# A change to a kernel

A Trainium2 kernel in raw Bass. Each change is traced through the code before it is run; then its result is given, and at the end why.

## The inputs

From the reference program:

~~~python
kernel_name = 'mk_perceiver_d1_seqx_r4_2d76fa'
~~~

The reference program's inputs, by name, type and shape:

~~~text
x: float32 [64, 32, 256]
ctx_1024: float32 [64, 257, 256]
L0_xattn_w_q: float32 [256, 1024]
L0_xattn_w_k: float32 [256, 1024]
L0_xattn_w_v: float32 [256, 1024]
L0_xattn_w_o: float32 [1024, 256]
L0_attn_Wq: float32 [256, 256]
L0_attn_Wk: float32 [256, 256]
L0_attn_Wv: float32 [256, 256]
L0_attn_Wo: float32 [256, 256]
L0_attn_bo: float32 [256]
L0_ffn_w_gate: float32 [704, 256]
L0_ffn_w_up: float32 [704, 256]
L0_ffn_w_down: float32 [256, 704]
~~~

## The kernel

This version passes the check below. Parts that the changes do not touch are left out, as marked.

~~~python
from contextlib import ExitStack
import concourse.bass as bass
from concourse import mybir
P = 128
ALU = mybir.AluOpType
ACT = mybir.ActivationFunctionType
F32 = mybir.dt.float32
U32 = mybir.dt.uint32
AX_X = mybir.AxisListType.X
LN_EPS = 1e-5
MASK_ADD = -10000.0
NEG_HUGE = -3.0e38
# ... lines 13 to 16 left out
QBLK = 16
class Chain:
    def __init__(self, eng, sem, per_tile):
        self.eng, self.sem, self.per_tile = eng, sem, per_tile
    def begin(self, tile):
        self.base, self.n = tile * self.per_tile, 0
    def __call__(self, ins):
        self.n += 1
        assert self.n <= self.per_tile
        ins.then_inc(self.sem, 1)
        self.eng.wait_ge(self.sem, self.base + self.n)
    def end(self):
        assert self.n == self.per_tile, (self.n, self.per_tile)
def perceiver_layer(nc, x, ctx_1024, xw_q, xw_k, xw_v, xw_o, sw_q, sw_k, sw_v, sw_o, sb_o,
                    w_gate, w_up, w_down, out):
    B, SQ, D = x.shape
    SK = ctx_1024.shape[1]
    XI = xw_q.shape[1]
    F = w_gate.shape[0]
    H = 16
    XD, SD = XI // H, D // H
    N = B * SQ
    T = N // P
    BT = P // SQ
    KD = D // P
    XP = XI // P
    FC = -(-F // P)
    FR = F - (FC - 1) * P
    NB, FB = D // QBLK, F // QBLK
# ... lines 46 to 49 left out
    with ExitStack() as ctx:
        def sb(name, shape, dt=F32):
            return ctx.enter_context(nc.sbuf_tensor(name, shape, dt))
        def sem(name):
            return ctx.enter_context(nc.semaphore(name))
        bank = [ctx.enter_context(nc.psum_tensor(f"bank{i}", [P, 512], F32)) for i in range(4)]
        bank45 = ctx.enter_context(nc.psum_tensor("bank45", [P, 2, 512], F32))
# ... lines 57 to 60 left out
        ident = sb("ident", [P, P])
# ... lines 62 to 67 left out
        wgT = sb("wgT", [P, KD, F])
        wuT = sb("wuT", [P, KD, F])
        wdT = sb("wdT", [P, FC, D])
        neg_half = sb("neg_half", [P, T])
# ... lines 72 to 74 left out
        xall = sb("xall", [P, T, D])
        NBLK = 2 * FC * NB + KD * FB
        WB = -(-NBLK // T)
        WS = WB * QBLK
        w_raw = sb("w_raw", [P, T * WS])
        needs_all_keys = sb("needs_all_keys", [P, 1], mybir.dt.int32)
        w_gate_at, w_up_at, w_down_at = 0, FC * D, 2 * FC * D
        SLAB = BT * SK * D // P
        with ExitStack() as st1:
            def psb(name, shape, dt=F32):
                return st1.enter_context(nc.sbuf_tensor("x_" + name, shape, dt))
            crows = psb("first_keys", [P, T, D])
            stats, mv = psb("ln_stats", [P, T, 6]), psb("ln_mv", [P, T, 2])
            ve, rstd = psb("ln_ve", [P, T]), psb("ln_rstd", [P, T])
# ... lines 89 to 136 left out
            with nc.Block() as block:
                @block.sync
                def _(sp):
# ... lines 140 to 144 left out
                    def load_weight(dst, w, done):
                        sp.dma_start(dst[:], w.rearrange("(c p) n -> p c n", p=P)).then_inc(done, 16)
# ... lines 147 to 153 left out
                    for at, w in ((w_gate_at, w_gate), (w_up_at, w_up)):
                        dst = w_raw[:, at:at + FC * D].rearrange("p (c d) -> p c d", c=FC)
                        sp.dma_start(dst[:, 0:FC - 1, :],
                                     w[0:(FC - 1) * P, :].rearrange("(c p) d -> p c d", p=P)).then_inc(s_w, 16)
                        sp.dma_start(dst[0:FR, FC - 1, :], w[(FC - 1) * P:F, :]).then_inc(s_w, 16)
                    sp.dma_start(w_raw[:, w_down_at:w_down_at + KD * F].rearrange("p (c f) -> p c f", c=KD),
                                 w_down.rearrange("(c p) f -> p c f", p=P)).then_inc(s_w, 16)
                    for dst, w in ((swq, sw_q), (swk, sw_k), (swv, sw_v), (swo, sw_o)):
                        sp.dma_start(dst[:], w.rearrange("(c p) n -> p c n", p=P)).then_inc(s_load, 16)
# ... lines 163 to 169 left out
                def _(pool):
                    def masks():
# ... lines 172 to 174 left out
                        for g in range(HG):
                            rows = slice(g * SQ, (g + 1) * SQ)
# ... lines 177 to 181 left out
                        pool.sem_inc(s_const_ready, 1)
                    def blanks():
# ... lines 184 to 186 left out
                        nc.gpsimd.memset(w_raw[:], 0.0).then_inc(s_zeroed, 1)
# ... lines 188 to 190 left out
                        for g in range(HG):
                            rows = slice(g * SQ, (g + 1) * SQ)
# ... lines 193 to 205 left out
                    for part, (t0, t1) in enumerate(((0, T0), (T0, T))):
                        pool.wait_ge(s_ve, part + 1)
                        nc.gpsimd.tensor_tensor(rstd[:, t0:t1], ve[:, t0:t1], neg_half[:, t0:t1],
                                                ALU.pow).then_inc(s_rstd, 1)
# ... lines 210 to 215 left out
                    pool.sem_inc(s_topsall, 1)
                @block.tensor
                def _(pe):
# ... lines 219 to 251 left out
                    def project_v(t):
                        for half in range(2):
                            for k in range(KD):
                                last = nc.tensor.matmul(bank45[:, half, :], xcT[:, KD + k, :],
                                                        xwv[:, k, half * 512:(half + 1) * 512],
                                                        start=(k == 0), stop=(k == KD - 1))
                        last.then_inc(s_v, 1)
# ... lines 259 to 308 left out
                def _(act):
                    def turned(src):
                        return src.rearrange("p (k n) -> p k n", n=P)
                    def copy_xc(t):
                        act.wait_ge(s_t, t + 1)
                        nc.scalar.copy(xcT[:], turned(bank[1][:])).then_inc(s_tc, 1)
                    def copy_q(t):
                        act.wait_ge(s_q, t + 1)
                        nc.scalar.copy(qT[:].rearrange("p (a j) n -> p a (j n)", a=2), bank67[:]).then_inc(s_qc, 1)
# ... lines 318 to 320 left out
                    def copy_v(t):
                        act.wait_ge(s_v, t + 1)
                        nc.scalar.copy(v[:].rearrange("p (a n) -> p a n", a=2), bank45[:]).then_inc(s_vc, 1)
                    def copy_o(t):
                        act.wait_ge(s_o, t + 1)
                        nc.scalar.copy(oT[:].rearrange("p (a j) n -> p a (j n)", a=2), bank45[:]).then_inc(s_oc, 1)
# ... lines 327 to 339 left out
                def _(dve):
                    def tile_of(buf, t):
                        return buf[:, bass.ds(t, 1), :].rearrange("p o d -> p (o d)")
                    def normalise(t):
                        nc.vector.tensor_scalar(xn[:], tile_of(xall, t), mv[:, bass.ds(t, 1), 0:1].rearrange(
                            "p o e -> p (o e)"), rstd[:, bass.ds(t, 1)], ALU.subtract, ALU.mult)
                        nc.vector.tensor_copy(c_now[:], tile_of(crows, t)).then_inc(s_xn, 1)
                    def spread_k(t):
                        dve.wait_ge(s_k, t + 1)
                        for a in range(2):
                            for i in range(2):
                                rows = slice(i * XD, (i + 1) * XD)
                                last = nc.vector.tensor_copy(
                                    kb[rows, 4 * a:4 * a + 4, :, i, :].rearrange("p j b k -> p (j b) k"),
                                    bank[2 + a][rows, :].rearrange("p (n k) -> p n k", k=SQ))
                        last.then_inc(s_kc, 1)
                    def softmax_shift(t):
# ... lines 357 to 362 left out
                        nc.vector.tensor_tensor(pr[:], pr[:], pm[:].unsqueeze(2).to_broadcast([P, H, SQ]),
                                                ALU.subtract).then_inc(s_sh, 1)
# ... lines 365 to 372 left out
                    def softmax_divide(t):
# ... lines 374 to 378 left out
                        for b in range(BT):
                            rows = slice(b * SQ, (b + 1) * SQ)
                            step(nc.vector.transpose(pT[rows, :, rows], pr[rows, :, :]))
                        dve.sem_inc(s_p, 1)
# ... lines 383 to 390 left out
                    def add_residual(t):
                        dve.wait_ge(s_y, t + 1)
                        nc.vector.tensor_tensor(tile_of(xall, t), bank[1][:, 0:D], tile_of(xall, t),
                                                ALU.add).then_inc(s_x1, 1)
                    dve.sem_inc(s_x1, 1)
                    dve.sem_inc(s_slu, 1)
# ... lines 397 to 399 left out
                    for part, (t0, t1) in enumerate(((0, T0), (T0, T))):
# ... lines 401 to 408 left out
                        dve.sem_inc(s_ve, 1)
# ... lines 410 to 452 left out
                    dve.sem_inc(s_reach, 1)
# ... lines 454 to 456 left out
                    dve.sem_inc(s_tops, 1)
                    dve.wait_ge(s_topsall, 1)
                    fin(nc.vector.tensor_scalar(twice[:], tops_all[:, 0:1], tops_all[:, 1:2], 2.0 * XD ** -0.5,
                                                 ALU.mult, ALU.mult))
# ... lines 461 to 496 stand in the diff
            xnT = psb("xnT_all", [P, KD, N])
            stats = psb("ln_stats", [P, T, 6])
            mv = psb("ln_mv", [P, T, 2])
            ve = psb("ln_ve", [P, T])
# ... lines 501 to 550 left out
            with nc.Block() as block:
                @block.sync
                def _(sp):
                    with failed(sp):
                        sp.dma_start(xall[:], x_dram).then_inc(s_xl, 16)
                        sp.sem_inc(s_yd, 16)
                        with sp.Fori(0, B) as b:
# ... lines 558 to 565 left out
                            sp.dma_start(y_scratch[bass.ds(b * SQ, SQ), :], y[:]).then_inc(s_yd, 16)
# ... lines 567 to 570 left out
                def _(pool):
                    with failed(pool):
                        pool.wait_ge(s_ve, 1)
                        nc.gpsimd.tensor_tensor(rstd[:], ve[:], neg_half[:], ALU.pow).then_inc(s_rstd, 1)
                @block.tensor
                def _(pe):
                    with failed(pe):
# ... lines 578 to 586 left out
                        pe.sem_inc(s_ct, 1)
# ... lines 588 to 656 left out
                def _(act):
                    with failed(act):
# ... lines 659 to 663 left out
                        act.sem_inc(s_kvc, 1)
                        act.sem_inc(s_yc, 1)
                        with act.Fori(0, B) as b:
                            act.wait_ge(s_ct, b + 2)
                            nc.scalar.copy(ctxT[:], keys[:, :, 0:SK]).then_inc(s_cc, 1)
                            for n in range(NKV):
                                act.wait_ge(s_kv, b * NKV + n + 1)
                                if n < XP:
                                    nc.scalar.copy(kT[:, n, :], bank45[:, n % 2, 0:SK]).then_inc(s_kvc, 1)
# ... lines 673 to 692 left out
                            nc.scalar.copy(y[:], bank67[0:SQ, 1, 0:D]).then_inc(s_yc, 1)
                @block.vector
                def _(dve):
                    with failed(dve):
# ... lines 697 to 705 left out
                        nc.vector.tensor_scalar(ve[:], mv[:, :, 1], LN_EPS, None, ALU.add).then_inc(s_ve, 1)
                        dve.wait_ge(s_rstd, 1)
                        for t in range(T):
                            if t >= 2:
                                dve.wait_ge(s_xt, t - 1)
                            nc.vector.tensor_scalar(xn[:, t % 2, :], xall[:, t, :], mv[:, t, 0:1], rstd[:, t:t + 1],
                                                    ALU.subtract, ALU.mult).then_inc(s_xn, 1)
# ... lines 713 to 716 left out
                        with dve.Fori(0, B) as b:
                            step.begin(b)
                            dve.wait_ge(s_q, b + 1)
                            for half in range(2):
                                rows = slice(half * XD, (half + 1) * XD)
                                nc.vector.tensor_copy(
                                    qz[rows, :, :].rearrange("p (j o) q -> p o j q", o=2)[:, half],
                                    bank[0][rows, 0:XP * SQ].rearrange("p (j q) -> p j q", j=XP)).then_inc(s_qc, 1)
                            for g in range(G):
# ... lines 726 to 735 left out
                                dve.sem_inc(s_p, 1)
                            step.end()
                        dve.wait_ge(s_yl, 16)
                        nc.vector.tensor_tensor(xall[:].rearrange("p t d -> p (t d)"),
                                                xall[:].rearrange("p t d -> p (t d)"),
                                                xnT[:].rearrange("p k n -> p (k n)"), ALU.add).then_inc(s_x1, 1)
                        dve.wait_ge(s_x1, 1)
# ... lines 743 to 750 stand in the diff
            a_kb = psb("a_kblocks", [P, KD, BT, HT, SQ])
            a_v = psb("a_v", [P, D])
            a_s = psb("a_s", [P, H, SQ])
            a_sT = psb("a_sT", [P, H, SQ])
            a_m = psb("a_m", [P, H])
            a_sum = psb("a_sum", [P, H])
            a_inv = psb("a_inv", [P, H])
            a_pT = psb("a_pT", [P, H, P])
# ... lines 759 to 761 left out
            f_stats, f_mv, f_ve, f_rstd = psb("f_stats", [P, 6]), psb("f_mv", [P, 4]), psb("f_ve", [P, 1]), \
                psb("f_rstd", [P, 1])
            f_xn = psb("f_xn", [P, D])
            f_pow = psb("f_pow", [P, F])
            f_amax, f_scale, f_inv = psb("f_amax", [P, FB]), psb("f_scale", [P, FB]), psb("f_inv", [P, FB])
            f_xq = psb("f_xq", [P, D])
            f_xqT = psb("f_xqT", [P, KD, P])
            f_th = psb("f_tanh", [P, F])
            f_h = psb("f_h", [P, F])
            f_hn = psb("f_hn", [P, F])
            f_hq = psb("f_hq", [P, F])
# ... lines 773 to 779 stand in the diff
            s_a_qk, s_a_qc, s_a_kb1 = sem("a_q_k1_projected"), sem("a_qT_ready"), sem("a_kblocks1_ready")
            s_a_v, s_a_vc = sem("a_v_projected"), sem("a_v_ready")
            s_a_s, s_a_sh, s_a_e = sem("a_scores"), sem("a_shifted"), sem("a_exp_ready")
            s_a_st, s_a_pd, s_a_pa = sem("a_exp_turned"), sem("a_probsT_dve_ready"), sem("a_probsT_act_ready")
            s_a_o, s_a_oc = sem("a_out"), sem("a_out_ready")
            s_a_ot, s_a_otc = sem("a_out_turned"), sem("a_outT_ready")
            s_a_y, s_a_res, s_x2 = sem("a_y_projected"), sem("a_residual_ready"), sem("x2_ready")
            s_f_ve, s_f_rstd = sem("f_var_ready"), sem("f_rstd_ready")
            s_f_xq, s_f_xt, s_f_xc = sem("f_xq_ready"), sem("f_xq_turned"), sem("f_xqT_ready")
# ... lines 789 to 804 stand in the diff
                    sp.sem_inc(s_stored, 16)
                    with sp.Fori(0, T) as t:
                        sp.wait_ge(s_f_out, t + 1)
                        sp.dma_start(out_dram[:, bass.ds(t, 1), :].rearrange("p o d -> p (o d)"),
                                     f_out[:]).then_inc(s_stored, 16)
                    sp.wait_ge(s_stored, 16 * T + 16)
                @block.gpsimd
                def _(pool):
                    def root(ve, rstd, ready, done, t):
                        pool.wait_ge(ready, t + 1)
                        nc.gpsimd.tensor_tensor(rstd[:], ve[:], neg_half[:, 0:1], ALU.pow).then_inc(done, 1)
                    def residual(t):
# ... lines 817 to 827 stand in the diff
                    steps(pool, step)
                @block.tensor
                def _(pe):
                    pe.wait_ge(s_clear, 2)
# ... lines 832 to 842 left out
                    def turn_h(t):
                        pe.wait_ge(s_f_hq, t + 1)
                        for c in range(FC):
                            m = P if c < FC - 1 else FR
                            last = nc.tensor.transpose(bank45[0:m, c // 4, (c % 4) * P:(c % 4 + 1) * P],
                                                       f_hq[:, c * P:c * P + m], ident[:])
                        last.then_inc(s_f_ht, 1)
                    def turn_xn(t):
                        pe.wait_ge(s_n_xn, t + 1)
                        for k in range(KD):
                            last = nc.tensor.transpose(bank[0][:, k * P:(k + 1) * P], n_xn[:, k * P:(k + 1) * P],
                                                       ident[:])
                        last.then_inc(s_n_xt, 1)
                    def down_product(t, shifted):
                        pe.wait_ge(s_f_hc, t + 1)
                        if shifted is not None:
                            pe.wait_ge(s_a_sh, shifted)
                        for c in range(FC):
                            last = nc.tensor.matmul(bank[2][:, 0:D], f_hqT[:, c, :], wdT[:, c, :],
                                                    start=(c == 0), stop=(c == FC - 1))
                        last.then_inc(s_f_d, 1)
                    def turn_xq(t, copied):
                        pe.wait_ge(s_a_vc, copied)
                        pe.wait_ge(s_f_xq, t + 1)
                        for k in range(KD):
                            last = nc.tensor.transpose(bank67[:, 1, k * P:(k + 1) * P], f_xq[:, k * P:(k + 1) * P],
                                                       ident[:])
                        last.then_inc(s_f_xt, 1)
                    def gate_up(t):
                        pe.wait_ge(s_f_xc, t + 1)
                        for w, dst, done in ((wgT, bank45, s_f_g), (wuT, bank67, s_f_u)):
                            for k in range(KD):
                                for c0, c1 in ((0, 512), (512, F)):
                                    last = nc.tensor.matmul(dst[:, c0 // 512, 0:c1 - c0], f_xqT[:, k, :],
                                                            w[:, k, c0:c1], start=(k == 0), stop=(k == KD - 1))
                            last.then_inc(done, 1)
                    def values(t):
                        pe.wait_ge(s_a_vc, t + 1)
                        pe.wait_ge(s_a_pd, t + 1)
                        pe.wait_ge(s_a_pa, t + 1)
                        for h in range(H):
                            last = nc.tensor.matmul(bank[1][:, h * SD:(h + 1) * SD], a_pT[:, h, :],
                                                    a_v[:, h * SD:(h + 1) * SD], start=True, stop=True)
                        last.then_inc(s_a_o, 1)
                    def project_qk(t, added):
                        pe.wait_ge(s_n_xc, t + 1)
                        if added is not None:
                            pe.wait_ge(s_f_out, added)
                        for w, j, dst in ((swk, 0, bank[2][:, 0:P]), (swq, 0, bank[3][:, 0:P]),
                                          (swq, 1, bank[3][:, P:2 * P]), (swk, 1, bank[3][:, 2 * P:3 * P])):
                            for k in range(KD):
                                last = nc.tensor.matmul(dst, w[:, k, j * P:(j + 1) * P], n_xnT[:, k, :],
                                                        start=(k == 0), stop=(k == KD - 1))
                            if w is swk:
                                last.then_inc(s_a_qk if j else s_a_k0, 1)
                    def project_v(t, hidden):
                        if hidden is not None:
                            pe.wait_ge(s_f_h, hidden)
                        for k in range(KD):
                            last = nc.tensor.matmul(bank67[:, 1, D:2 * D], n_xnT[:, k, :], swv[:, k, :],
                                                    start=(k == 0), stop=(k == KD - 1))
                        last.then_inc(s_a_v, 1)
                    def turn_o(t):
                        pe.wait_ge(s_a_oc, t + 1)
                        for k in range(KD):
                            last = nc.tensor.transpose(bank[0][:, k * P:(k + 1) * P], a_o[:, k * P:(k + 1) * P],
                                                       ident[:])
                        last.then_inc(s_a_ot, 1)
                    def output(t):
                        pe.wait_ge(s_a_otc, t + 1)
                        for k in range(KD):
# ... lines 914 to 940 stand in the diff
                @block.scalar
                def _(act):
                    act.wait_ge(s_clear, 2)
                    def turned(src, n):
                        return src.rearrange("p (k n) -> p k n", n=P)[:, 0:n, :]
                    def copy_h(t):
                        act.wait_ge(s_f_ht, t + 1)
                        src = bank45[:].rearrange("p a (c n) -> p (a c) n", n=P)
                        nc.scalar.copy(f_hqT[0:FR, FC - 1, :], src[0:FR, FC - 1, :])
                        nc.scalar.copy(f_hqT[:, 0:FC - 1, :], src[:, 0:FC - 1, :]).then_inc(s_f_hc, 1)
                    def copy_xn(t):
                        act.wait_ge(s_n_xt, t + 1)
                        nc.scalar.copy(n_xnT[:], turned(bank[0][:, :], KD)).then_inc(s_n_xc, 1)
                    def exp(t):
                        act.wait_ge(s_a_sh, t + 1)
                        nc.scalar.activation(a_s[:], a_s[:], ACT.Exp).then_inc(s_a_e, 1)
                    def copy_xq(t):
                        act.wait_ge(s_f_xt, t + 1)
                        nc.scalar.copy(f_xqT[:], turned(bank67[:, 1, :], KD)).then_inc(s_f_xc, 1)
                    def scatter(t):
                        act.wait_ge(s_a_st, t + 1)
                        for b in (2, 3):
                            rows = slice(b * SQ, (b + 1) * SQ)
                            last = nc.scalar.copy(a_pT[rows, :, rows], a_sT[rows, :, :])
                        last.then_inc(s_a_pa, 1)
                    def tanh(t):
                        act.wait_ge(s_f_g, t + 1)
                        nc.scalar.activation(f_th[:], bank45[:].rearrange("p a n -> p (a n)")[:, 0:F], ACT.Tanh,
                                             scale=0.5).then_inc(s_f_th, 1)
                    def copy_qk(t):
                        act.wait_ge(s_a_qk, t + 1)
                        nc.scalar.copy(a_qT[:], turned(bank[3][:, :], KD)).then_inc(s_a_qc, 1)
# ... lines 973 to 976 left out
                        last.then_inc(s_a_kb1, 1)
                    def copy_v(t):
                        act.wait_ge(s_a_v, t + 1)
                        nc.scalar.copy(a_v[:], bank67[:, 1, D:2 * D]).then_inc(s_a_vc, 1)
# ... lines 981 to 999 stand in the diff
                            copy_oT(t)
                        if project:
                            copy_v(t + 1)
# ... lines 1003 to 1024 stand in the diff
                        a_step(nc.vector.scalar_tensor_tensor(
                            out=a_s[:], in0=bank[2][:].rearrange("p (h k) -> p h k", h=H), scalar=D ** -0.5,
                            in1=causal[:].unsqueeze(1).to_broadcast([P, H, SQ]), op0=ALU.mult, op1=ALU.add))
# ... lines 1028 to 1044 stand in the diff
                        a_step(nc.vector.tensor_reduce(a_sum[:], a_s[:], AX_X, ALU.add))
                        dve.wait_ge(s_a_st, t + 1)
                        for b in (0, 1):
                            rows = slice(b * SQ, (b + 1) * SQ)
                            last = nc.vector.tensor_copy(a_pT[rows, :, rows], a_sT[rows, :, :])
                        last.then_inc(s_a_pd, 1)
                        a_step(nc.vector.reciprocal(a_inv[:], a_sum[:]))
                    def add_out(t):
                        dve.wait_ge(s_f_d, t + 1)
# ... lines 1054 to 1059 stand in the diff
                            in1=bank45[:].rearrange("p a n -> p (a n)")[:, 0:F], op0=ALU.add, op1=ALU.mult))
                        dve.wait_ge(s_f_u, t + 1)
                        nc.vector.scalar_tensor_tensor(
                            out=f_h[:], in0=f_h[:], scalar=0.5,
                            in1=bank67[:].rearrange("p a n -> p (a n)")[:, 0:F], op0=ALU.mult,
                            op1=ALU.mult).then_inc(s_f_h, 1)
                    def divide(t):
                        dve.wait_ge(s_a_o, t + 1)
                        nc.vector.tensor_tensor(a_o[:].rearrange("p (h d) -> p h d", h=H),
                                                bank[1][:, 0:D].rearrange("p (h d) -> p h d", h=H),
                                                a_inv[:].unsqueeze(2).to_broadcast([P, H, SD]),
                                                ALU.mult).then_inc(s_a_oc, 1)
                    def scale_h(t):
                        dve.wait_ge(s_f_h, t + 1)
                        scale_blocks(nc, f_step, blocks(f_h[:]), blocks(f_hn[:]), f_amax[:], f_scale[:], f_inv[:], FB)
                    def spread_k(t):
                        dve.wait_ge(s_a_k0, t + 1)
                        nc.vector.tensor_tensor(
                            a_kb[:, 0],
                            bank[2][:, 0:P].rearrange("p (b k) -> p b k", b=BT).unsqueeze(2)
                            .to_broadcast([P, BT, HT, SQ]),
                            head_rows[:].unsqueeze(1).unsqueeze(3).to_broadcast([P, BT, HT, SQ]),
                            ALU.mult).then_inc(s_a_kb0, 1)
                    def add_y(t):
                        dve.wait_ge(s_a_y, t + 1)
                        dve.wait_ge(s_a_res, t + 1)
                        a_step(nc.vector.tensor_tensor(tile_of(t), bank[1][:, 0:D], a_res[:], ALU.add))
                        dve.sem_inc(s_x2, 1)
                        a_step.end()
# ... lines 1089 to 1122 stand in the diff
    nc.vector.tensor_scalar(mv[:, 0:1], stats[:, 1:2], stats[:, 4:5], 0.5, ALU.add, ALU.mult)
    nc.vector.tensor_scalar(mv[:, 1:2], stats[:, 1:2], stats[:, 4:5], 0.5, ALU.subtract, ALU.mult)
    step(nc.vector.tensor_scalar(mv[:, 2:3], stats[:, 2:3], stats[:, 5:6], 1.0 / n, ALU.add, ALU.mult))
    step(nc.vector.scalar_tensor_tensor(out=mv[:, 3:4], in0=mv[:, 1:2], scalar=mv[:, 1:2], in1=mv[:, 2:3],
                                        op0=ALU.mult, op1=ALU.add))
def scale_blocks(nc, step, w, xn, amax, scale, inv, nb):
    step(nc.vector.tensor_reduce(amax, w, AX_X, ALU.max, apply_absolute_value=True))
    step(nc.vector.tensor_scalar(scale, amax, 1.0 / 6.0, 1e-12, ALU.mult, ALU.max))
    step(nc.vector.reciprocal(inv, scale))
    step(nc.vector.tensor_tensor(xn, w, inv.unsqueeze(2).to_broadcast([P, nb, QBLK]), ALU.mult))
def round_blocks(nc, step, xn, p2, scale, nb, out, done):
    flat = xn.rearrange("p n e -> p (n e)")
    step(nc.vector.tensor_scalar(p2.bitcast(U32), flat.bitcast(U32), EXPONENT_BITS, None, ALU.bitwise_and))
    step(nc.vector.tensor_scalar(p2, p2, 1.0, ROUND_MAGIC, ALU.max, ALU.mult))
    step(nc.vector.scalar_tensor_tensor(out=flat, in0=flat, scalar=BELOW_ONE, in1=p2, op0=ALU.mult, op1=ALU.add))
    step(nc.vector.tensor_tensor(flat, flat, p2, ALU.subtract))
    nc.vector.tensor_tensor(out, xn, scale.unsqueeze(2).to_broadcast([P, nb, QBLK]), ALU.mult).then_inc(done, 1)
# ... lines 1140 to 1142 left out
def kernel(**inputs):
# ... lines 1144 to 1149 left out
    for name in _INS:
        a = _np.ascontiguousarray(inputs[name])
        arrays[f"in_{name}_dram"] = a
        args.append(nc.dram_tensor(f"in_{name}_dram", a.shape, _mybir.dt.from_np(a.dtype), kind="ExternalInput").ap())
    for i, (shape, dtype) in enumerate(_OUTS):
        dt = _mybir.dt.from_np(_np.dtype(dtype))
        args.append(nc.dram_tensor(f"out_{i}_dram", shape, dt, kind="ExternalOutput").ap())
# ... lines 1157 to 1160 left out
~~~

## The check

Each version is built for the chip and then run in the instruction-level simulator with its race detector on. The run must end, and the outputs must be finite and agree with the reference within bounds. A version can fail by a data race, a semaphore race, a deadlock, NaN or inf, wrong values, a read of memory that it has not written, or a refusal by the build. The simulator fills memory that was never written with NaN and refuses most reads of bytes that still belong to an earlier tile. The race detector takes semaphore waits and drains, with what follows from them, as order. Queue order serves between TensorE's matmuls and transposes, except in the row-tile case below; on another engine it does not order a compute instruction's write after an earlier compute instruction's read, whatever the distance. It also counts as data races, when nothing orders them, two engines on one PSUM bank and 32-partition quadrant, reads included; two matmuls from different row tiles of one tiling mode into one bank and quadrant; and two Pool instructions in which different Q7 cores both read or both write the same 16 partitions, the cores being counted from each operand's start partition. A wait on an engine's compute instruction covers its earlier compute instructions. Most reads of SBUF or PSUM bytes last written under another tensor's name are refused, padding included.

## Change 1, to the kernel above

~~~diff
--- before.py
+++ after.py
@@ -461,36 +461,6 @@
                     fin(nc.vector.tensor_scalar(needs_all_keys[:], twice[:], SCORE_ROOM, 0.0, ALU.is_le,
                                                  ALU.is_equal))
                     fin.end()
-            s_wt, s_wtc = sem("weights_turned"), sem("weights_copied")
-            groups = []
-            for at, dst in ((w_gate_at, wgT), (w_up_at, wuT)):
-                for k in range(KD):
-                    for c0, c1 in ((0, 4), (4, FC)):
-                        n = min(c1 * P, F) - c0 * P
-                        groups.append(([(at + c * D + k * P, P, min(P, F - c * P), (c - c0) * P)
-                                        for c in range(c0, c1)], P, n, dst[:, k, c0 * P:c0 * P + n]))
-            for c0 in range(0, FC, 2):
-                for rows, cs in ((P, [c for c in (c0, c0 + 1) if F - c * P >= P]),
-                                 (FR, [c for c in (c0, c0 + 1) if F - c * P < P])):
-                    if cs:
-                        groups.append(([(w_down_at + k * F + c * P, rows, P, (i * KD + k) * P)
-                                        for i, c in enumerate(cs) for k in range(KD)], rows, len(cs) * D,
-                                       wdT[0:rows, cs[0]:cs[-1] + 1, :].rearrange("p c d -> p (c d)")))
-            with nc.Block() as block:
-                @block.tensor
-                def _(pe):
-                    for n, (parts, rows, width, dst) in enumerate(groups):
-                        if n >= 4:
-                            pe.wait_ge(s_wtc, n - 3)
-                        for src, m, r, col in parts:
-                            last = nc.tensor.transpose(bank[n % 4][0:m, col:col + r], w_raw[0:r, src:src + m],
-                                                       ident[0:r, 0:r])
-                        last.then_inc(s_wt, 1)
-                @block.scalar
-                def _(act):
-                    for n, (parts, rows, width, dst) in enumerate(groups):
-                        act.wait_ge(s_wt, n + 1)
-                        nc.scalar.copy(dst, bank[n % 4][0:rows, 0:width]).then_inc(s_wtc, 1)
         with ExitStack() as st1:
             def psb(name, shape, dt=F32):
                 return st1.enter_context(nc.sbuf_tensor("g_" + name, shape, dt))
@@ -743,8 +713,8 @@
         with ExitStack() as st2:
             def psb(name, shape, dt=F32):
                 return st2.enter_context(nc.sbuf_tensor(name, shape, dt))
-            n_stats, n_mv, n_ve, n_rstd = psb("n_stats", [P, 6]), psb("n_mv", [P, 4]), psb("n_ve", [P, 1]), \
-                psb("n_rstd", [P, 1])
+            n_stats, n_mv, n_ve, n_rstd = psb("n_stats", [P, T, 6]), psb("n_mv", [P, T, 2]), psb("n_ve", [P, T]), \
+                psb("n_rstd", [P, T])
             n_xn = psb("n_xn", [P, D])
             n_xnT = psb("n_xnT", [P, KD, P])
             a_qT = psb("a_qT", [P, KD, P])
@@ -773,7 +743,8 @@
             f_hqT = psb("f_hqT", [P, FC, P])
             f_out = psb("f_out", [P, D])
             s_clear = sem("pads_cleared")
-            s_n, s_a, s_f = sem("n_dve_steps"), sem("a_dve_steps"), sem("f_dve_steps")
+            s_n, s_a = sem("n_dve_steps"), sem("a_dve_steps")
+            s_fx, s_f = sem("x_dve_steps"), sem("f_dve_steps")
             s_n_ve, s_n_rstd, s_n_xn = sem("n_var_ready"), sem("n_rstd_ready"), sem("n_xn_ready")
             s_n_xt, s_n_xc = sem("n_xn_turned"), sem("n_xnT_ready")
             s_a_k0, s_a_kb0 = sem("a_k0_projected"), sem("a_kblocks0_ready")
@@ -789,16 +760,65 @@
             s_f_g, s_f_u, s_f_th, s_f_h = sem("f_gate"), sem("f_up"), sem("f_tanh_ready"), sem("f_hidden_ready")
             s_f_hq, s_f_ht, s_f_hc = sem("f_hq_ready"), sem("f_hq_turned"), sem("f_hqT_ready")
             s_f_d, s_f_out, s_stored = sem("f_down"), sem("f_out_ready"), sem("out_stored")
-            N_STEPS, A_STEPS, F_STEPS = 3, 5, 3 + 1 + 8 + 1 + 8
+            A_STEPS, X_STEPS, F_STEPS = 5, 3 + 1 + 8, 1 + 8
             def steps(eng, step):
-                step(-1, False, True, False, False)
-                step(0, True, True, False, False)
-                step(1, True, True, True, False)
-                with eng.Fori(2, T - 1) as t:
-                    step(t, True, True, True, True)
-                step(T - 1, True, False, True, True)
-                step(T, False, False, True, True)
-                step(T + 1, False, False, False, True)
+                for t in range(-1, 3):
+                    step(t, True, t >= 0, t >= 1, t >= 2, False)
+                with eng.Fori(3, T - 1) as t:
+                    step(t, True, True, True, True, True)
+                for t in range(T - 1, T + 3):
+                    step(t, False, t < T, t <= T, t <= T + 1, True)
+            s_wt, s_wtc = sem("weights_turned"), sem("weights_copied")
+            groups = []
+            for at, dst in ((w_gate_at, wgT), (w_up_at, wuT)):
+                for k in range(KD):
+                    for c0, c1 in ((0, 4), (4, FC)):
+                        n = min(c1 * P, F) - c0 * P
+                        groups.append(([(at + c * D + k * P, P, min(P, F - c * P), (c - c0) * P)
+                                        for c in range(c0, c1)], P, n, dst[:, k, c0 * P:c0 * P + n]))
+            for c0 in range(0, FC, 2):
+                for rows, cs in ((P, [c for c in (c0, c0 + 1) if F - c * P >= P]),
+                                 (FR, [c for c in (c0, c0 + 1) if F - c * P < P])):
+                    if cs:
+                        groups.append(([(w_down_at + k * F + c * P, rows, P, (i * KD + k) * P)
+                                        for i, c in enumerate(cs) for k in range(KD)], rows, len(cs) * D,
+                                       wdT[0:rows, cs[0]:cs[-1] + 1, :].rearrange("p c d -> p (c d)")))
+            with nc.Block() as block:
+                @block.tensor
+                def _(pe):
+                    for n, (parts, rows, width, dst) in enumerate(groups):
+                        if n >= 4:
+                            pe.wait_ge(s_wtc, n - 3)
+                        for src, m, r, col in parts:
+                            last = nc.tensor.transpose(bank[n % 4][0:m, col:col + r], w_raw[0:r, src:src + m],
+                                                       ident[0:r, 0:r])
+                        last.then_inc(s_wt, 1)
+                @block.scalar
+                def _(act):
+                    for n, (parts, rows, width, dst) in enumerate(groups):
+                        act.wait_ge(s_wt, n + 1)
+                        nc.scalar.copy(dst, bank[n % 4][0:rows, 0:width]).then_inc(s_wtc, 1)
+                @block.vector
+                def _(dve):
+                    step = Chain(dve, s_n, 3)
+                    step.begin(0)
+                    for t in range(T):
+                        last = nc.vector.bn_stats(n_stats[:, t, :], xall[:, t, :])
+                    step(last)
+                    for t in range(T):
+                        last = nc.vector.bn_aggr(n_mv[:, t, :], n_stats[:, t, :])
+                    step(last)
+                    step(nc.vector.tensor_scalar(n_ve[:], n_mv[:, :, 1], LN_EPS, None, ALU.add))
+                    dve.sem_inc(s_n_ve, 1)
+                    dve.wait_ge(s_n_rstd, 1)
+                    nc.vector.tensor_scalar(n_xn[:], xall[:, 0, :], n_mv[:, 0, 0:1], n_rstd[:, 0:1], ALU.subtract,
+                                            ALU.mult).then_inc(s_n_xn, 1)
+                @block.gpsimd
+                def _(pool):
+                    nc.gpsimd.memset(a_pT[:], 0.0).then_inc(s_clear, 1)
+                    nc.gpsimd.memset(f_hqT[:], 0.0).then_inc(s_clear, 1)
+                    pool.wait_ge(s_n_ve, 1)
+                    nc.gpsimd.tensor_tensor(n_rstd[:], n_ve[:], neg_half[:], ALU.pow).then_inc(s_n_rstd, 1)
             with nc.Block() as block:
                 @block.sync
                 def _(sp):
@@ -817,11 +837,9 @@
                         pool.wait_ge(s_a_sh, t + 1)
                         nc.gpsimd.tensor_tensor(a_res[:], xall[:, bass.ds(t, 1), :].rearrange("p o d -> p (o d)"),
                                                 bo_rows[:], ALU.add).then_inc(s_a_res, 1)
-                    def step(t, attend, project, gate, down):
-                        if gate:
+                    def step(t, project, attend, norm, gate, down):
+                        if norm:
                             root(f_ve, f_rstd, s_f_ve, s_f_rstd, t - 1)
-                        if project:
-                            root(n_ve, n_rstd, s_n_ve, s_n_rstd, t + 1)
                         if attend:
                             pool.wait_ge(s_clear, 2)
                             residual(t)
@@ -914,27 +932,27 @@
                             last = nc.tensor.matmul(bank[1][:, 0:D], a_oT[:, k, :], swo[:, k, :],
                                                     start=(k == 0), stop=(k == KD - 1))
                         last.then_inc(s_a_y, 1)
-                    def step(t, attend, project, gate, down):
+                    def step(t, project, attend, norm, gate, down):
+                        if gate:
+                            turn_xq(t - 2, t + 1 if attend else T)
                         if attend:
                             scores(t)
-                        if down:
-                            turn_h(t - 2)
                         if project:
                             turn_xn(t + 1)
                         if down:
-                            down_product(t - 2, t + 1 if attend else None)
+                            turn_h(t - 3)
                         if gate:
-                            turn_xq(t - 1, t + 1 if attend else T)
-                            gate_up(t - 1)
+                            gate_up(t - 2)
+                        if down:
+                            down_product(t - 3, t + 1 if attend else None)
+                        if project:
+                            project_qk(t + 1, t - 2 if down else None)
                         if attend:
                             pe.wait_ge(s_x2, t + 1)
                             values(t)
-                        if project:
-                            project_qk(t + 1, t - 1 if down else None)
-                        if attend:
                             turn_o(t)
                         if project:
-                            project_v(t + 1, t if gate else None)
+                            project_v(t + 1, t - 1 if gate else None)
                         if attend:
                             output(t)
                     steps(pe, step)
@@ -981,19 +999,19 @@
                     def copy_oT(t):
                         act.wait_ge(s_a_ot, t + 1)
                         nc.scalar.copy(a_oT[:], turned(bank[0][:, :], KD)).then_inc(s_a_otc, 1)
-                    def step(t, attend, project, gate, down):
-                        if down:
-                            copy_h(t - 2)
+                    def step(t, project, attend, norm, gate, down):
+                        if gate:
+                            copy_xq(t - 2)
                         if project:
                             copy_xn(t + 1)
+                        if down:
+                            copy_h(t - 3)
                         if attend:
                             exp(t)
                         if gate:
-                            copy_xq(t - 1)
+                            tanh(t - 2)
                         if attend:
                             scatter(t)
-                        if gate:
-                            tanh(t - 1)
                         if project:
                             copy_qk(t + 1)
                         if attend:
@@ -1003,22 +1021,19 @@
                     steps(act, step)
                 @block.vector
                 def _(dve):
-                    nc.vector.memset(a_pT[:], 0.0).then_inc(s_clear, 1)
-                    nc.vector.memset(f_hqT[:], 0.0).then_inc(s_clear, 1)
                     dve.sem_inc(s_x2, 1)
-                    dve.wait_ge(s_clear, 2)
-                    n_step = Chain(dve, s_n, N_STEPS)
                     a_step = Chain(dve, s_a, A_STEPS)
+                    x_step = Chain(dve, s_fx, X_STEPS)
                     f_step = Chain(dve, s_f, F_STEPS)
                     def tile_of(t):
                         return xall[:, bass.ds(t, 1), :].rearrange("p o d -> p (o d)")
                     def blocks(a):
                         return a.rearrange("p (n e) -> p n e", e=QBLK)
-                    def statistics(t, chain, stats, mv, ve, done):
-                        chain.begin(t)
-                        chain(nc.vector.bn_stats(stats[:], tile_of(t)))
-                        variance(nc, chain, stats, mv)
-                        nc.vector.tensor_scalar(ve[:], mv[:, 3:4], LN_EPS, None, ALU.add).then_inc(done, 1)
+                    def statistics(t):
+                        x_step.begin(t)
+                        x_step(nc.vector.bn_stats(f_stats[:], tile_of(t)))
+                        variance(nc, x_step, f_stats, f_mv)
+                        nc.vector.tensor_scalar(f_ve[:], f_mv[:, 3:4], LN_EPS, None, ALU.add).then_inc(s_f_ve, 1)
                     def shift(t):
                         a_step.begin(t)
                         dve.wait_ge(s_a_s, t + 1)
@@ -1028,17 +1043,20 @@
                         a_step(nc.vector.tensor_reduce(a_m[:], a_s[:], AX_X, ALU.max))
                         nc.vector.tensor_tensor(a_s[:], a_s[:], a_m[:].unsqueeze(2).to_broadcast([P, H, SQ]),
                                                 ALU.subtract).then_inc(s_a_sh, 1)
-                    def normalise_f(t):
+                    def normalise_f(t, turned):
                         dve.wait_ge(s_f_rstd, t + 1)
-                        f_step(nc.vector.tensor_scalar(f_xn[:], tile_of(t), f_mv[:, 0:1], f_rstd[:], ALU.subtract,
+                        x_step(nc.vector.tensor_scalar(f_xn[:], tile_of(t), f_mv[:, 0:1], f_rstd[:], ALU.subtract,
                                                        ALU.mult))
                         xv = blocks(f_xn[:])
-                        scale_blocks(nc, f_step, xv, xv, f_amax[:, 0:NB], f_scale[:, 0:NB], f_inv[:, 0:NB], NB)
-                        round_blocks(nc, f_step, xv, f_pow[:, 0:D], f_scale[:, 0:NB], NB, blocks(f_xq[:]), s_f_xq)
+                        scale_blocks(nc, x_step, xv, xv, f_amax[:, 0:NB], f_scale[:, 0:NB], f_inv[:, 0:NB], NB)
+                        if turned is not None:
+                            dve.wait_ge(s_f_xt, turned)
+                        round_blocks(nc, x_step, xv, f_pow[:, 0:D], f_scale[:, 0:NB], NB, blocks(f_xq[:]), s_f_xq)
+                        x_step.end()
                     def normalise_n(t):
-                        dve.wait_ge(s_n_rstd, t + 1)
-                        nc.vector.tensor_scalar(n_xn[:], tile_of(t), n_mv[:, 0:1], n_rstd[:], ALU.subtract,
-                                                ALU.mult).then_inc(s_n_xn, 1)
+                        nc.vector.tensor_scalar(n_xn[:], tile_of(t),
+                                                n_mv[:, bass.ds(t, 1), 0:1].rearrange("p o e -> p (o e)"),
+                                                n_rstd[:, bass.ds(t, 1)], ALU.subtract, ALU.mult).then_inc(s_n_xn, 1)
                     def sums(t):
                         dve.wait_ge(s_a_e, t + 1)
                         nc.vector.transpose(a_sT[:], a_s[:]).then_inc(s_a_st, 1)
@@ -1054,6 +1072,7 @@
                         dve.wait_ge(s_stored, 16 * t + 16)
                         nc.vector.tensor_tensor(f_out[:], bank[2][:, 0:D], tile_of(t), ALU.add).then_inc(s_f_out, 1)
                     def hidden(t):
+                        f_step.begin(t)
                         dve.wait_ge(s_f_th, t + 1)
                         f_step(nc.vector.scalar_tensor_tensor(
                             out=f_h[:], in0=f_th[:], scalar=1.0,
@@ -1089,34 +1108,30 @@
                     def round_h(t):
                         round_blocks(nc, f_step, blocks(f_hn[:]), f_pow[:], f_scale[:], FB, blocks(f_hq[:]), s_f_hq)
                         f_step.end()
-                    def step(t, attend, project, gate, down):
+                    def step(t, project, attend, norm, gate, down):
+                        if project and attend:
+                            normalise_n(t + 1)
+                        if norm:
+                            statistics(t - 1)
                         if attend:
                             shift(t)
-                        if gate:
-                            statistics(t - 1, f_step, f_stats, f_mv, f_ve, s_f_ve)
-                        if project:
-                            statistics(t + 1, n_step, n_stats, n_mv, n_ve, s_n_ve)
-                            n_step.end()
-                        if gate:
-                            normalise_f(t - 1)
-                        if project:
-                            normalise_n(t + 1)
+                        if norm:
+                            normalise_f(t - 1, t - 1 if gate else None)
                         if attend:
                             sums(t)
                         if down:
-                            add_out(t - 2)
+                            add_out(t - 3)
                         if gate:
-                            hidden(t - 1)
+                            hidden(t - 2)
+                            scale_h(t - 2)
+                        if project:
+                            spread_k(t + 1)
                         if attend:
                             divide(t)
                         if gate:
-                            scale_h(t - 1)
-                        if project:
-                            spread_k(t + 1)
+                            round_h(t - 2)
                         if attend:
                             add_y(t)
-                        if gate:
-                            round_h(t - 1)
                     steps(dve, step)
 def variance(nc, step, stats, mv):
     n = 256
~~~

### Trace

**Step 1. Hunks in order.**
- The weight-turning block (`s_wt`, `s_wtc`, `groups`, `bank[0..3]`, `w_raw` into `wgT`, `wuT`, `wdT`) leaves its place before the fallback stage.
- `n_stats`, `n_mv`, `n_ve`, `n_rstd` grow to hold T tiles.
- `s_fx` is added beside `s_n`, `s_a`, `s_f`. `N_STEPS` goes, `X_STEPS` = 12 and `F_STEPS` = 9.
- `steps` becomes a deeper pipeline: project t+1, attend t, norm t-1, gate t-2, down t-3.
- The turning block returns inside `st2`, with Vector statistics for all tiles, `n_xn` for tile 0, and Pool memsets of `a_pT` and `f_hqT` raising `s_clear`.
- Pool drops the n root and keeps the f root under `norm`.
- The PE, Act and DVE orders change; DVE gains `x_step` and an `s_f_xt` wait before `f_xq`.

**Step 2. Trip ranges.** The steps run -1..2, then 3..T-2, then T-1..T+2. Project covers tiles 0..T-1 (tile 0 in step -1, tile T-1 in step T-2). Norm covers 0..T-1 (steps 1..T), gate covers 0..T-1 (steps 2..T+1), and down covers 0..T-1 (steps 3..T+2). Every tile passes every stage once.

**Step 3. Chain counts.** The x chain has `bn_stats` 1, `variance` 2, `f_xn` 1, `scale_blocks` 4 and the chained part of `round_blocks` 4, which is 12 = 3+1+8. The f chain has hidden 1, scale 4, round 4 = 9. The a chain has 2 in `shift`, 2 in `sums`, 1 in `add_y` = 5. No assertion fires.

**Step 4. The prelude block.** Each `step(last)` waits on the last of T instructions and so covers the earlier ones. `s_n_ve` rises after the third wait, Pool answers with `s_n_rstd`, and DVE waits for 1 before writing `n_xn`. `neg_half` is [P, T], matching `n_ve`. `s_clear` reaches 2 from the two Pool memsets, whose targets are in SBUF, so Pool may write them. All of `a_pT` and `f_hqT` is written under its own name before use. `n_mv[:, :, 1]` is fully written by T `bn_aggr` calls. This closes.

**Step 5. `n_xn` reuse.** Does `normalise_n(t+1)` overwrite `n_xn` while `turn_xn(t)` reads it? In step t-1 DVE ran `spread_k(t)`, which waits `s_a_k0` at t+1. That increment comes from `project_qk(t)`, later on PE than `turn_xn(t)`, so the read is over.

**Step 6. Shared Vector buffers.** `f_scale` and `f_pow` serve both halves. `normalise_f(t-1)` follows `round_h(t-3)` of the previous step, with the chained waits of `add_y` and `statistics` between. `scale_h(t-2)` follows `normalise_f`, with `hidden`'s chained wait between. `round_h(t-2)` comes before any new write of `f_scale`. `f_xq` is guarded by `dve.wait_ge(s_f_xt, turned)`: with turned = t-1, `turn_xq(t-2)` has ended.

**Step 7. bank45 in a middle step.** PE order at step t=3 is `turn_xq(1, 4)`, `scores(3)`, `turn_xn(4)`, `turn_h(0)`, `gate_up(1)`, `down_product(0, 4)`. `turn_h(0)` writes `bank45[0:m, c // 4, ...]`, both banks. Before overwriting, it waits `s_f_hq` ≥ 1, which follows `hidden(0)`, so the previous gate values have been read.

The reader of its result is Act: `copy_h(0)` waits `s_f_ht` ≥ 1 and copies `src = bank45[:]` into `f_hqT`.

The next PE writer of bank45 is `gate_up(1)`: `for w, dst, done in ((wgT, bank45, s_f_g), ...)`. Its only wait is `pe.wait_ge(s_f_xc, t + 1)`, here `s_f_xc` ≥ 2. What raises that to 2? It is `copy_xq(1)`.

Act's order in step 3 is `copy_xq(1)`, `copy_xn(4)`, `copy_h(0)`. The increment therefore comes from an instruction ahead of `copy_h(0)`, and a wait covers only that instruction and earlier ones. The wait that would cover `copy_h(0)` is `pe.wait_ge(s_f_hc, t + 1)` in `down_product(0)`, which PE now issues after `gate_up(1)`. In the old order `down_product` stood before `gate_up`, and that wait protected bank45.

Could another PE wait between `turn_h(0)` and `gate_up(1)` close it? The two are adjacent calls in PE's `step`, and both bodies are printed in full. Waits before `turn_h(0)` cannot cover a copy that itself waits on `turn_h(0)`. So nothing orders Act's read of bank45 before the matmul write.

On the machine, `copy_xq(1)` may be finished well before `turn_h(0)` ends, so the first gate matmul can follow the last transpose at once, while Act is only starting `copy_h(0)`. The Trainium skill's page on PSUM says that TensorE writing and ScalarE reading one bank × quadrant together is a collision, which the hardware neither stalls nor arbitrates. Here the turned hidden values can also be overwritten before they are copied. The pair is unordered at every step that has both gate and down, from t=3 on.

**Step 8. bank67 in the tail.** `turn_xq(t-2)` writes `bank67[:, 1, 0:D]`, which `hidden(t-3)` reads. In the loop `project_v` of the previous step waits `s_f_h`, and into step T the `s_a_oc` wait in `turn_o(T-1)` covers `hidden(T-3)`. In step T+1, `turn_xq(T-1)` waits only `s_a_vc` ≥ T and `s_f_xq` ≥ T. The latter comes from `normalise_f(T-1)`, which DVE runs before `hidden(T-2)`. PE's step T has `turn_h(T-3)`, `gate_up(T-2)` and `down_product(T-3, None)`, none waiting on `hidden(T-2)`. This is a second unordered pair, met later.

**Step 9. Deadlock.** `normalise_f` waits on `turn_xq`, which is first in PE's step and needs only earlier steps' results. `down_product` needs `shift(t)`, ahead of `add_out` on DVE. `project_qk` needs `add_out(t-3)`, whose product PE has already issued. `spread_k` needs `project_qk`, and `hidden` ahead of it needs only `gate_up` and `tanh`. `values` needs `sums` and `scatter`, which precede `divide`. No cycle appears.

**Step 10. Weighing.** Chain counts, prelude and tile coverage hold. The first fault expected is the unordered pair `copy_h(0)` reading bank45 against `gate_up(1)` writing it at t=3, present on every schedule as a missing order. The bank67 tail race follows. Wrong values could result too, but the race detector should report first.

Verdict before the run: it fails with a data race (chance of passing: 3 in 100).

### Result

The version failed with a data race.

~~~text
PsumBankConflict: PSUM bank conflict (core 0): PE WRITE(bank2) and the earlier DVE READ(bank2) both use PSUM bank 2, partitions 0-31, and nothing orders them: the earlier instruction is DVE instruction #574 and engine PE is only synchronized with DVE instructions through #573.
Prior Instruction I-2315 : DVE TensorScalarPtr wait:S[a_scores]>=1 out=[dt.float32@a_s_set:[[512, 128], [1, 512]]] in=[dt.float32@bank2_set:[[512, 128], [1, 512]], 0.0625, dt.float32@causal_set:[[32, 128], [0, 16], [1, 32]]] op0=AluOpType.mult reverse0=False op1=AluOpType.add reverse1=False apply_transpose=False is_tensor_scalar_addr=False is_scalar_tensor_tensor=True is_tensor_tensor_scan=False negate_second_output=False  update:S[a_dve_steps]++1
Current Instruction I-1769 :  PE Matmult wait:S[n_xnT_ready]>=2 out=[dt.float32@bank2_set:[[512, 128], [1, 128]]] in=[dt.float32@n_xnT_set:[[256, 128], [1, 128]], dt.float32@swk_set:[[512, 128], [1, 128]]] start_tensor_calc=True stop_tensor_calc=False tile_size=(128, 128) tile_position=(0, 0) 
~~~

## Trying a fix

The message sets a PE write of bank2 against an earlier DVE read. DVE #574 waits `a_scores` >= 1, so it is the `scalar_tensor_tensor` of `shift(0)`. The PE matmul waits `n_xnT_ready` >= 2 and reads `swk`: the first product of `project_qk(1)`, in step 0. PE is synchronized with DVE only through #573. The change set `project_qk` before `values`, whose `s_a_pd` wait had covered `shift`. With `down` false, in steps 0 to 2, neither `down_product` nor `added` supplies another. The repair must wait for `s_a_sh` >= t+1 before `project_qk`. That keeps the new order, and the count rises after the bank has been read. The same slip stands in two more places: `gate_up` needs `s_f_hc` for `copy_h` (trace step 7), and `turn_xq` needs `s_f_h` for `hidden` (trace step 8).

~~~diff
--- before.py
+++ after.py
@@ -935,4 +935,6 @@
                     def step(t, project, attend, norm, gate, down):
                         if gate:
+                            if down:
+                                pe.wait_ge(s_f_h, t - 2)
                             turn_xq(t - 2, t + 1 if attend else T)
                         if attend:
@@ -943,8 +945,12 @@
                             turn_h(t - 3)
                         if gate:
+                            if down:
+                                pe.wait_ge(s_f_hc, t - 2)
                             gate_up(t - 2)
                         if down:
                             down_product(t - 3, t + 1 if attend else None)
                         if project:
+                            if attend:
+                                pe.wait_ge(s_a_sh, t + 1)
                             project_qk(t + 1, t - 2 if down else None)
                         if attend:
~~~

The three waits order the readers of bank2, bank45 and bank67 before the next PE writes. `shift(t)` needs only `scores(t)`, `copy_h(t-3)` only `turn_h(t-3)` and earlier copies, and `hidden(t-3)` belongs to the step before, so no cycle forms. The next increment of each semaphore depends on PE work behind the wait. The other banks and the reused SBUF buffers look ordered. What remains is a hazard in a left-out line, such as the waits of `scores`. Chance of passing: 87 in 100.

The patched version passed the check.

The run confirms that the patched version passes the simulator check; it was not run on a chip. The patch cures the reported fault: the matmul now waits until `shift(t)` has read bank2. Nothing of the change is given up; where `down` holds, the new `s_a_sh` wait repeats the one in `down_product`. The waits on `s_f_hc` and `s_f_h` mend trace steps 7 and 8, but no run tested either alone.

## Why change 1 failed

The deciding rule comes from the message and from the Trainium skill's page on PSUM: a TensorE write and a VectorE read on one bank and quadrant at the same time collide, and nothing arbitrates. Before the change, waits in two calls ahead of `project_qk` covered the read: `s_a_pd` in `values`, and `s_n_xn` in `turn_xn`, because `normalise_n(t+1)` came after `shift(t)` on DVE. Both moves together opened the gap. A chip can be harmed as well (not run): scores may be read wrongly or overwritten early.

The trace in hindsight. The outcome was reached by another cause: step 7 decided it with bank45 at t=3, while the message reports bank2 in step 0.

Step 10 is false: "The first fault expected is the unordered pair `copy_h(0)`"; the first reported is `shift(0)` against `project_qk(1)`. Step 9's "`project_qk` needs `add_out(t-3)`" describes only the steps with `down`; in steps 0, 1 and 2 `added` is None, so no such wait covers `shift(t)` there. Its finding that no cycle appears is not touched by this. The trace never checked bank2 for a missing order.

Steps 7 and 8 hold against the code, though the failing run stopped before showing either pair. The patched version has neither: before `gate_up`, PE waits for `s_f_hc` ≥ t-2, which at t=3 is `copy_h(0)`, and in step T+1 the wait before `turn_xq(T-1)` is for `s_f_h` ≥ T-1, which is `hidden(T-2)`.

To carry over. When calls are reordered in a software pipeline, on the matmul engine or on an engine whose signals it waits for, list for each bank a matmul writes the earlier accesses by other engines and the wait covering each, and do so separately for the first and last steps, where conditional stages and their waits are absent.
